# A change to a kernel

A Trainium2 kernel in raw Bass. Each change is traced through the code before it is run; then its result is given, and at the end why.

## The inputs

From the reference program:

~~~python
kernel_name = 'mk_gps_d1_gnn_r8_59c911'
~~~

The reference program's inputs, by name, type and shape:

~~~text
x: float32 [1250, 768]
src: int32 [21250]
dst: int32 [21250]
L0_gnn_norm_g: float32 [768]
L0_gnn_norm_b: float32 [768]
L0_gnn_W1: float32 [768, 768]
L0_gnn_a_src1: float32 [4, 192]
L0_gnn_a_dst1: float32 [4, 192]
L0_gnn_b1: float32 [768]
L0_gnn_W2: float32 [768, 192]
L0_gnn_a_src2: float32 [2, 96]
L0_gnn_a_dst2: float32 [2, 96]
L0_gnn_b2: float32 [192]
L0_gnn_Wu: float32 [960, 768]
L0_gnn_bu: float32 [768]
L0_mix_kqv_w: float32 [2304, 768]
L0_mix_kqv_b: float32 [2304]
L0_mix_proj_w: float32 [768, 768]
L0_mix_proj_b: float32 [768]
L0_mix_w: float32 [12, 32, 64]
L0_ffn_router_w: float32 [8, 768]
L0_ffn_w1: float32 [8, 256, 768]
L0_ffn_w2: float32 [8, 768, 256]
~~~

## The kernel

This version passes the check below. Parts that the changes do not touch are left out, as marked.

~~~python
import math
from contextlib import ExitStack
import concourse.bass as bass
from concourse import mybir
P = 128
def gps_layer(nc, x, src, dst, norm_g, norm_b, W1, a_src1, a_dst1, b1, W2, a_src2, a_dst2, b2, Wu, bu,
              kqvT, kq_b, v_b, projT, proj_b, mix_w, routerT, w1T, w2T, out):
    F32, F32R, BF16 = mybir.dt.float32, mybir.dt.float32r, mybir.dt.bfloat16
    I32, U32, U16, U8 = mybir.dt.int32, mybir.dt.uint32, mybir.dt.uint16, mybir.dt.uint8
    ALU, ACT, AX = mybir.AluOpType, mybir.ActivationFunctionType, mybir.AxisListType
    N, D = x.shape
    NT = -(-N // P)
    T = NT * P
    LAST = N - (NT - 1) * P
    KD = D // P
    HALF = D // 2
    H1, C1 = a_src1.shape
    H2, C2 = a_src2.shape
    MH, HD, M = mix_w.shape
    E, _, FI = w1T.shape
# ... lines 21 to 31 left out
    S2 = C2 + 2
    SO = H2 * S2
    S1 = SO + 1
    NS = 2 * H1 + 2 * H2 * H1
    WX = C1 + 2 + 2 * H2
# ... lines 37 to 41 left out
    with ctx:
        def sb(name, shape, dt=F32):
            return ctx.enter_context(nc.sbuf_tensor("sb_" + name, shape, dt))
        ident, ones = sb("ident", [P, P]), sb("ones", [P, P])
        BW = (2 * KW - 1) * P
        before = sb("before", [P, BW])
# ... lines 48 to 51 left out
        rs1, rs2 = sb("rs1", [P, NT]), sb("rs2", [P, NT])
# ... lines 53 to 55 left out
        row_t = sb("row_t", [P, D])
        row_b = sb("row_b", [P, D])
        b2_r, as2_r, ad2_r = (accb[:, i * H2 * C2:(i + 1) * H2 * C2] for i in range(3))
# ... lines 59 to 63 left out
        KD_ = sb("KD", [P, 3, P])
        gb_c = sb("gb_c", [P, 3, KD])
        eps_c, less_c = sb("eps_c", [P, 1]), sb("less_c", [P, 1])
        scol, a02 = sb("scol", [P, 2 * H1, NT]), sb("a02", [P, H1, NT])
# ... lines 68 to 74 stand in the diff
        of_tokens = sb("of_tokens", [P, 4 * NT, E])
        prob, pm, sel, gate = (of_tokens[:, i * NT:(i + 1) * NT, :] for i in range(4))
        s_all = of_tokens[:, 0:NT * NS // E, :].rearrange("p a e -> p (a e)").rearrange("p (t j) -> p t j", j=NS)
        iota8, iota8i = sb("iota8", [P, E]), sb("iota8i", [P, E], I32)
        warm = sb("warm", [P, 2])
        r10, run = sb("r10", [P, NT]), sb("run", [P, E])
        END = 229344
        BASE = END - 178560 - 8160
        def at(name, off, shape, dt=F32):
            return nc.alloc_sbuf_tensor_at(name, shape, dt, offset=BASE + off)
        EARLY = 178560
# ... lines 86 to 93 left out
        ucol = at("ucol", EARLY + 7680, [P, H1, 2, NT])
# ... lines 95 to 108 left out
        SL = [107840 + i * 2 * W6 for i in range(3)]
        w_hi = [at(f"w_hi{i}", SL[i], [P, KD, HALF], F32R) for i in range(3)]
        w_lo = [at(f"w_lo{i}", SL[i] + W6, [P, KD, HALF], F32R) for i in range(3)]
        w_raw = [at(f"w_raw{i}", SL[i] + W6, [P, KD, HALF]) for i in range(3)]
        TAIL = SL[2] + 2 * W6
# ... lines 114 to 121 left out
        ubuf = [at(f"ubuf{i}", TAIL + 1536 * i, [P, HALF]) for i in range(UR)]
# ... lines 123 to 129 stand in the diff
        w1_t = [at(f"w1_t{i}", SL[2] + 6336 + 3072 * i, [P, KD, P]) for i in range(2)]
# ... lines 131 to 134 left out
        pen = [at(f"pen{i}", TAIL + 5120 + 2560 * i if i < 4 else SL[2] + 2560 * (i - 4), [P, T], BF16) for i in range(NT)]
        u1_row = [at(f"u1_row{h}", 98080 if h == 0 else 10240 * (h - 1), [P, T]) for h in range(H1)]
        u2_row = [at(f"u2_row{h}", 103200 if h == 0 else 10240 * h - 5120, [P, T]) for h in range(H1)]
# ... lines 138 to 143 stand in the diff
        wuoT = at("wuoT", 92960, [P, 2, KD, C2])
        x1T = [at(f"x1T{i}", o, [P, 3, P]) for i, o in enumerate((104320, 105856, 38912))]
        h2 = at("h2", 30720, [P, NT, H2, S2])
        h2_rows = h2[:, :, :, :].rearrange("p t e c -> p t (e c)")
        bias2 = row_b[:, 400:400 + SO]
        a2_row = [at(f"a2_row{h}", 5120 * h, [P, T]) for h in range(H2)]
        u1_row_b = [at(f"u1_row_b{h}", 10240 + 5120 * h, [P, T]) for h in range(H2)]
        u2_row_b = [at(f"u2_row_b{h}", 20480 + 5120 * h, [P, T]) for h in range(H2)]
        o2 = at("o2", 0, [P, NT, H2 * C2])
        x1 = at("x1", 61440, [P, NT, D])
        o2T = [[at(f"o2T{i}{j}", 7680 + 1024 * (2 * i + j), [C2, 2, P], F32R) for j in range(2)] for i in range(2)]
        junk_y = at("junk_y", 105472, [P, D], BF16)
        yrow = [at(f"yrow{i}", 108544 + 3072 * i, [P, D]) for i in range(4)]
        f1_all, f2_all = at("f1_all", 132512, [P, E, KD, FI]), at("f2_all", 12288, [P, E, 2, D])
        NP_ = (2 * N + E * (P - 1)) // P
        NM = 2 * NT + E
        LT0 = 139 + NM
# ... lines 161 to 167 stand in the diff
        mark_g = at("mark_g", 4608, [P, 2 * NT, 3, NP_], BF16)
        spare = [7936]
        def small(name, shape, dt=F32):
            size = 4 if dt != BF16 else 2
            here = spare[0]
# ... lines 173 to 179 stand in the diff
        g2 = small("g2", [P, 2 * NT])
        g_part = [small(f"g_part{i}", [P, 2 * NT], BF16) for i in range(3)]
        beyond, list_f, gates, owner_f = (small(n, [P, NP_]) for n in ("beyond", "list_f", "gates", "owner_f"))
# ... lines 183 to 193 left out
        def dram(name, shape, dt=F32):
# ... lines 195 to 199 left out
        s_d, m_d = dram("s_d", (2 * H1 * NT, P)), dram("m_d", (H1 * 2 * NT, P))
        v_d, b1w2_d = dram("v_d", (D, D)), dram("b1w2_d", (1, WX))
        y_d = dram("y_d", (T, D))
        def row_of(d, k):
            return d.rearrange("(k t) p -> k (t p)", t=NT)[k:k + 1, :].broadcast_to([P, T])
        def sem(name):
            return ctx.enter_context(nc.semaphore(name))
        bank_full = [sem(f"bank_full{i}") for i in range(8)]
        bank_free = [sem(f"bank_free{i}") for i in range(8)]
        consts_in, edges_in, rows_in, router_in = sem("consts_in"), sem("edges_in"), sem("rows_in"), sem("router_in")
# ... lines 210 to 212 left out
        w_hi_done, w_split = sem("w_hi_done"), sem("w_split")
# ... lines 214 to 237 left out
        cnt_done, max_done = sem("cnt_done"), sem("max_done")
        m_done = sem("m_done")
        m_out = [sem(f"m_out{i}") for i in range(H1)]
        u_row_in = [sem(f"u_row_in{i}") for i in range(H1)]
        leak_done, z_done, e_done, p_done, p_used = (sem(n) for n in ("leak_done", "z_done", "e_done", "p_done", "p_used"))
        g_in, g_hi_done, g_split = sem("g_in"), sem("g_hi_done"), sem("g_split")
        mean_done, sq_done, rs3_done = sem("mean_done"), sem("sq_done"), sem("rs3_done")
        y_done, tables_done = sem("y_done"), sem("tables_done")
# ... lines 246 to 252 stand in the diff
        gate_done, send_done = sem("gate_done"), sem("send_done")
# ... lines 254 to 296 left out
        for j, (c, m) in enumerate(Q_MAIN):
            reserve("q", c, m)
            if j and Q_MAIN[j - 1][1] % 2 == 0:
# ... lines 300 to 308 stand in the diff
                if (hf, t) == (0, 1):
# ... lines 310 to 319 left out
        for hf in range(2):
# ... lines 321 to 338 left out
        SPREAD_AT = 5
# ... lines 340 to 378 left out
        def psum(*name):
            return bank[groups[name][0]]
# ... lines 381 to 385 left out
        def finished(eng, *name):
            b, used = groups[name]
            eng.wait_ge(bank_full[b], used + 1)
            return bank[b]
        def evacuated(eng, *name):
            b, used = groups[name]
            eng.wait_ge(bank_free[b], used + 1)
        def evacuated_all(eng, stage):
            last = {}
            for name in order:
                if name[0] == stage:
                    last[groups[name][0]] = name
            for name in last.values():
                evacuated(eng, *name)
        def full(*name):
            return bank_full[groups[name][0]]
        def free(*name):
            return bank_free[groups[name][0]]
# ... lines 404 to 408 left out
        LOADS = [(2, kT, 0, None), (1, kT, 1, None), (0, W1, None, None), (2, vT, None, ("b1w2",)),
# ... lines 410 to 412 left out
        K0, WA, WV, PR, Q0, U0, A0 = 0, 2, 3, 4, 5, 7, 9
# ... lines 414 to 420 stand in the diff
        @block.sync
        def _(sp):
# ... lines 423 to 512 left out
            for h in range(H1):
                sp.dma_start(a_row[h][:, :], row_of(s_d, h)).then_inc(a_in[h], 16)
# ... lines 515 to 525 stand in the diff
            def load_expert(w_all, w, e):
# ... lines 527 to 532 stand in the diff
            for e in range(E):
                load_expert(f2_all, w2T, e)
# ... lines 535 to 540 stand in the diff
        @block.gpsimd
        def _(pool):
# ... lines 543 to 588 left out
            for i in range(NT):
                r = slice(i * P, (i + 1) * P)
                pool.dma_start(cnt[i][:, :], table_rows[0][r, :]).then_inc(cnt_in[i], 16)
            for i in range(NT):
# ... lines 593 to 623 stand in the diff
            nc.gpsimd.iota(cst_i[:, 138:139], pattern=[[0, 1]], base=0, channel_multiplier=1).then_inc(tables_done, 1)
            nc.gpsimd.iota(cst_i[:, 139:139 + 2 * NT], pattern=[[0, 2], [1, NT]], base=0, channel_multiplier=0).then_inc(tables_done, 1)
            nc.gpsimd.iota(cst_i[:, 139 + 2 * NT:LT0], pattern=[[1, E]], base=0, channel_multiplier=0).then_inc(tables_done, 1)
            nc.gpsimd.iota(cst_i[:, LT0:LT0 + E * E], pattern=[[1, E], [-1, E]], base=0, channel_multiplier=0).then_inc(tables_done, 1)
            nc.gpsimd.memset(ones_b[:, :], 1.0).then_inc(tables_done, 1)
            nc.gpsimd.memset(tri[:, :], 1.0).then_inc(tables_done, 1)
# ... lines 630 to 641 stand in the diff
            def fetch_rows(a):
# ... lines 643 to 684 left out
        def split_gain_lo(dve, i):
            dve.wait_ge(w_hi_done, SPLITS.index(i) + 1)
            finished(dve, "wb", i - A0)
            for k in range(KD):
                ins = nc.vector.scalar_tensor_tensor(
                    out=w_lo[SLOT[i]][:, k, :], in0=w_raw[SLOT[i]][:, k, :], scalar=gb_c[:, 0, k:k + 1],
                    in1=w_hi[SLOT[i]][:, k, :].bitcast(F32), op0=ALU.mult, op1=ALU.subtract)
            ins.then_inc(w_split, 1)
# ... lines 693 to 697 left out
        def _(act):
            steps = [0]
            def step(ins):
                steps[0] += 1
                ins.then_inc(act_step, 1)
                act.wait_ge(act_step, steps[0])
# ... lines 704 to 844 left out
            def h1_out(hf, t):
                b = finished(act, "h1", hf, t)
                heads = h1[:, t, 2 * hf:2 * hf + 2, 0:SO].rearrange("p h (e c) -> p h e c", e=H2)
                nc.scalar.activation(heads[:, :, :, 0:C2], b[:, 0:HALF].rearrange("p (h e c) -> p h e c", h=2, e=H2),
                                     ACT.Copy, scale=rs2[:, t:t + 1]).then_inc(free("h1", hf, t), 1)
            def mask(dt, j):
# ... lines 851 to 856 stand in the diff
            weight_rows(0)
# ... lines 858 to 864 left out
            for hf in range(2):
                for t in range(NT):
# ... lines 867 to 874 left out
                    if (hf, t) == (0, 4):
# ... lines 876 to 907 stand in the diff
                for m in range(2):
# ... lines 909 to 918 left out
            for t in range(NT + 1):
# ... lines 920 to 926 left out
                if t:
                    nc.scalar.activation(lrow[:, (t - 1) * P:t * P], finished(act, "lrT", t - 1)[0:EM, 0:P],
                                         ACT.Copy).then_inc(free("lrT", t - 1), 1)
# ... lines 930 to 951 stand in the diff
                        finished(act, "fin", t - 2, 1)
# ... lines 953 to 955 left out
                if t == NT - 1:
                    root(5, slice(0, 6))
# ... lines 958 to 970 stand in the diff
                for h in range(2):
                    b = finished(act, "yT", a, h)
                    nc.scalar.activation(ygT[a % 2][:, 3 * h:3 * h + 3, :], transposed(b, h), ACT.Copy).then_inc(free("yT", a, h), 1)
# ... lines 974 to 984 left out
        def _(dve):
            steps = [0]
            def step(ins):
                steps[0] += 1
                ins.then_inc(dve_step, 1)
                dve.wait_ge(dve_step, steps[0])
# ... lines 991 to 1166 left out
            def masked_max(pen_t, rows_a, hs, dt):
                if maxima[0]:
                    dve.wait_ge(max_done, maxima[0])
                maxima[0] += 1
                for h in hs:
                    if rows_a is a_row and dt == 0:
                        dve.wait_ge(a_in[h], 16)
                    ins = nc.vector.tensor_tensor_reduce(
                        out=junk_m[:, :], in0=rows_a[h][:, :], in1=pen_t[:, :], scale=1.0, scalar=-3e38,
                        op0=ALU.subtract, op1=ALU.max, accum_out=mxc[:, h, dt:dt + 1])
                    step(ins) if h != hs[-1] else ins.then_inc(max_done, 1)
            def leaky_max(heads, h, n):
                mx, mc = mxc[:, h:h + n, :], mcol[:, h:h + n, :]
                step(nc.vector.tensor_tensor(mx, mx, scol[:, heads + h:heads + h + n, :], ALU.add))
                step(nc.vector.scalar_tensor_tensor(out=mc, in0=mx, scalar=SLOPE, in1=mx, op0=ALU.mult, op1=ALU.max))
                sc = scol[:, heads + h:heads + h + n, :]
                step(nc.vector.tensor_tensor(ucol[:, h:h + n, 0, :], sc, mc, ALU.subtract))
                nc.vector.scalar_tensor_tensor(out=ucol[:, h:h + n, 1, :], in0=sc, scalar=SLOPE, in1=mc, op0=ALU.mult,
                                               op1=ALU.subtract).then_inc(m_done, 1)
# ... lines 1186 to 1219 stand in the diff
                    h, st = seq[i]
                    if st == NT - 1:
                        finished(dve, stage, h, nbank - 1)
                    else:
                        dve.wait_ge(p_used, (h0 + h) * (NT - 1) + st + 1)
                def scores(i):
                    h, st = seq[i]
                    g = h0 * NT + i
                    if i >= 3:
                        slot_read(i - 3)
# ... lines 1230 to 1281 stand in the diff
                for dt in range(NT):
# ... lines 1283 to 1296 left out
            def root_begin(tiles):
                dve.wait_ge(sq_done, tiles[-1] + 1)
                roots[0] += 1
                s = slice(tiles[0], tiles[-1] + 1)
# ... lines 1301 to 1308 stand in the diff
                if t:
# ... lines 1310 to 1315 left out
            def over_e(v):
                return v.unsqueeze(2).broadcast_to([P, NT, E])
            step(nc.vector.tensor_tensor(pm[:, :, :], over_e(lgs[:, :, E]), lr[:, NT, 0:E].unsqueeze(1).broadcast_to([P, NT, E]), ALU.mult))
# ... lines 1319 to 1349 stand in the diff
                                         cst[:, P:P + NT].unsqueeze(1).broadcast_to([P, E, NT]), ALU.is_gt))
# ... lines 1351 to 1412 left out
            nc.vector.sem_inc(free("rank"), 1)
# ... lines 1414 to 1453 left out
        def _(pe):
# ... lines 1455 to 1635 left out
                nc.tensor.transpose(b[0:2 * NT, 0:P], ucol[:, h, :, :].rearrange("p k t -> p (k t)"), ident[:, :]).then_inc(full("mT", h), 1)
# ... lines 1637 to 1686 left out
            def aggregate(stage, h0, heads, rhs, stride, nbank, per):
# ... lines 1688 to 1699 stand in the diff
                                ins.then_inc(full(stage, h, i), 1)
                        if st < NT - 1:
                            ins.then_inc(p_used, 1)
            def keep_running(name, n):
# ... lines 1704 to 1710 stand in the diff
                for m in range(2):
# ... lines 1712 to 1749 left out
            for t in range(NT):
                evacuated(pe, "lrT", t)
                ins = nc.tensor.transpose(b[:, t * EM:(t + 1) * EM], lrow[:, t * P:(t + 1) * P], ident[0:EM, 0:EM])
# ... lines 1753 to 1761 stand in the diff
                    evacuated(pe, "o2T", t - 1)
# ... lines 1763 to 1870 left out
~~~

## The check

Each version is built for the chip and then run in the instruction-level simulator with its race detector on. The run must end, and the outputs must be finite and agree with the reference within bounds. A version can fail by a data race, a semaphore race, a deadlock, NaN or inf, wrong values, a read of memory that it has not written, or a refusal by the build. The simulator fills memory that was never written with NaN and refuses most reads of bytes that still belong to an earlier tile.

## Change 1, to the kernel above

~~~diff
--- before.py
+++ after.py
@@ -68,7 +68,7 @@
         mxc, mcol = sb("mxc", [P, H1, NT]), sb("mcol", [P, H1, NT])
         srow = sb("srow", [2 * H1 * NT, P])
         mrow = [sb("mrow", [2 * NT, P]), srow[0:2 * NT, :]]
-        rec = sb("rec", [P, 5])
+        rec = sb("rec", [P, NT])
         EM = E + 2
         rw_raw = sb("rw_raw", [P, KD, EM])
         lr = sb("lr", [P, NT + 1, EM])
@@ -123,7 +123,7 @@
         h1 = at("h1", 61440, [P, NT, H1, S1])
         cnt = [at(f"cnt{i}", SL[0] + 512 + 2560 * i if i < 7 else EARLY + 2560 * (i - 7), [P, T], U16) for i in range(NT)]
         ident_b = junk_d[:, 0:P]
-        a_row = [at(f"a_row{h}", 92960 + 5120 * h if h < 3 else TAIL, [P, T]) for h in range(H1)]
+        a_row = [at(f"a_row{h}", (98080, 103200, 92960, TAIL)[h], [P, T]) for h in range(H1)]
         sc_row = [before[0:NS, 0:512], at("sc_row1", EARLY + 5024, [NS, 512])[:, :], at("sc_row2", EARLY, [NS, 256])[:, :]]
         w2x = at("w2x", SL[2], [P, 2, 4, WX])
         w2_slots = w2x[:, :, :, :].rearrange("p f s n -> p (f s) n")
@@ -138,6 +138,14 @@
         RING = 40960
         vbuf = [at(f"vbuf{i}", RING + 5120 * i, [P, T]) for i in range(2)]
         pbuf = [at(f"pbuf{i}", RING + 10240 + 5120 * i if i < 2 else 92960, [P, T]) for i in range(3)]
+        ahead = at("ahead", 0, [P, KD, T])
+        AHEAD = 2
+        def in_fives(v):
+            return v.rearrange("p (a b) -> p a b", a=5)
+        def leaky_of(g):
+            return ahead[:, 0:5, 512 * g:512 * g + 256] if g < AHEAD else in_fives(vbuf[g % 2][:, :])
+        def weights_of(g):
+            return ahead[:, 0:5, 512 * g + 256:512 * g + 512] if g < AHEAD else in_fives(pbuf[g % 3][:, :])
         DE = D + EM
         wuo_hi, wuo_lo = at("wuo_hi", SL[1], [C2, 2, DE], F32R), at("wuo_lo", 98080, [C2, 2, DE], F32R)
         wuo_raw = at("wuo_raw", 98080, [C2, 2, DE])
@@ -161,7 +169,7 @@
         cst_i, cst = at("cst_i", 92160, [P, 256], I32), at("cst", 93184, [P, 256])
         tri, ones_b = at("tri", 94208, [P, P], BF16), at("ones_b", 94464, [P, P], BF16)
         bal = at("bal", 94816, [P, E])
-        lrow = at("lrow", 40960, [EM, T])
+        lrow = at("lrow", TAIL, [EM, T])
         lgs = of_tokens[:, 2 * NT:4 * NT, :].rearrange("p a e -> p (a e)")[:, 0:NT * EM].rearrange("p (t e) -> p t e", t=NT)
         mark_b = at("mark_b", 98304, [P, NM, P], BF16)
         mark_a, mark_m = at("mark_a", 0, [P, NM, NP_], BF16), at("mark_m", 1536, [P, NM, 2, NP_], BF16)
@@ -173,7 +181,8 @@
             spare[0] += -(-math.prod(shape[1:]) * size // 32) * 32
             return at(name, here, shape, dt)
         sel2, place, pick = small("sel2", [P, 2, NT, E]), small("place", [P, NT, E]), small("pick", [P, 2, NT, E])
-        chosen, full_of, lower = small("chosen", [P, NT, E], BF16), small("full_of", [P, E, NT]), small("lower", [P, E, E])
+        chosen, full_of, lower = small("chosen", [P, NT, E], BF16), small("full_of", [P, E, NT]), at("lower", 95712, [P, E, E])
+        rev = at("rev", 95968, [P, E])
         spot = small("spot", [P, NM])
         spot_i, spot_b, spot_a = (small(n, [P, NM], I32) for n in ("spot_i", "spot_b", "spot_a"))
         tiles_of, base_of, end_of, used_of = (small(n, [P, E]) for n in ("tiles_of", "base_of", "end_of", "used_of"))
@@ -246,7 +255,7 @@
         y_out = [sem(f"y_out{i}") for i in range(4)]
         f_in = sem("f_in")
         logits_done = sem("logits_done")
-        gain_done = sem("gain_done")
+        rec_done = sem("rec_done")
         soft_exp, prob_done, chosen_done = sem("soft_exp"), sem("prob_done"), sem("chosen_done")
         marks_done = sem("marks_done")
         fetch_done, owner_done, outside_done = sem("fetch_done"), sem("owner_done"), sem("outside_done")
@@ -300,9 +309,9 @@
                 reserve("qf", Q_MAIN[j - 1][0], Q_MAIN[j - 1][1] // 2)
             for name in after_q(j):
                 reserve(*name)
-        PEN_AT = {(0, 2): [0], (0, 3): [1], (0, 4): [2], (0, 6): [3], (1, 0): [4, 5], (1, 1): [6, 7], (1, 2): [8, 9]}
-        ROWS_AT = {(1, 5): 0, (1, 6): 1, (1, 8): 2}
-        LESS_AT = {(1, 3): [0], (1, 4): [1, 2], (1, 5): [3], (1, 6): [4, 5], (1, 7): [6], (1, 8): [7, 8], (1, 9): [9]}
+        PEN_AT = {(0, 1): [0], (0, 2): [1], (0, 3): [2], (0, 4): [3], (0, 9): [4, 5], (1, 0): [6, 7], (1, 1): [8, 9]}
+        ROWS_AT = {(1, 3): 0, (1, 6): 1}
+        LESS_AT = {(1, 2): [0, 1], (1, 3): [2, 3], (1, 4): [4, 5], (1, 5): [6, 7], (1, 6): [8, 9]}
         for hf in range(2):
             for t in range(NT):
                 reserve("u", hf, t)
@@ -414,7 +423,7 @@
         SLOT = [slot for slot, w, h, last in LOADS]
         LOADED = [16 * SLOT[:i + 1].count(slot) for i, slot in enumerate(SLOT)]
         SPLITS = [K0, K0 + 1, Q0, Q0 + 1, U0, U0 + 1, A0, A0 + 1]
-        MAX1 = 4 + (H1 - 1) * (NT - 4)
+        HEADS_01, MAX1 = 4 + 2 * (NT - 4), 4 + H1 * (NT - 4)
         ROOTS = [range(6), range(6, NT)]
         K_CONST, N_CONST = 3, 7
         block = ctx.enter_context(nc.Block())
@@ -515,11 +524,14 @@
             load_weights(A0 + 1)
             sp.dma_start(b2_r, b2.broadcast_to([P, H2 * C2])).then_inc(rows_in, 16)
             sp.dma_start(row_b[:, 0:WX], b1w2_d.broadcast_to([P, WX])).then_inc(rows_in, 16)
+            def shift_rows_out(h):
+                sp.wait_ge(m_done, h + 1)
+                sp.dma_start(m_d[2 * h * NT:2 * (h + 1) * NT, :].rearrange("(k t) p -> p k t", k=2), ucol[:, h, :, :],
+                             allow_slow_non_contiguous=True).then_inc(m_out[h], 16)
+            shift_rows_out(2)
             finished(sp, "agg", 0, 4)
             sp.dma_start(wuo_raw[:, :, 0:D], Wu[D:, :].rearrange("(k p) n -> p k n", p=C2)).then_inc(g_in, 16)
-            sp.wait_ge(m_done, H1)
-            sp.dma_start(m_d[2 * (H1 - 1) * NT:2 * H1 * NT, :].rearrange("(k t) p -> p k t", k=2), ucol[:, H1 - 1, :, :],
-                         allow_slow_non_contiguous=True).then_inc(m_out[H1 - 1], 16)
+            shift_rows_out(3)
             finished(sp, "agg", H1 - 1, 4)
             for t in range(NT):
                 sp.dma_start(x1[:, t, :], acc_d[t * P:(t + 1) * P, :]).then_inc(x_in[t], 16)
@@ -527,6 +539,8 @@
                 sp.dma_start(w_all[:, e, :, :], w[e].rearrange("(k p) n -> p k n", p=P)).then_inc(f_in, 16)
             sp.wait_ge(max_done, MAX1 + 2 * NT)
             for e in range(E - 1):
+                if e == 4:
+                    evacuated(sp, "lr")
                 load_expert(f1_all, w1T, e)
             evacuated_all(sp, "agg2")
             load_expert(f1_all, w1T, E - 1)
@@ -535,6 +549,9 @@
             for t in range(NT):
                 evacuated(sp, "fin", t, 0), evacuated(sp, "fin", t, 1)
                 sp.dma_start(out[t * P:t * P + rows(t), :], x1[0:rows(t), t, :]).then_inc(out_sent, 16)
+            for t in range(NT):
+                sp.wait_ge(y_done, t + 1)
+                sp.dma_start(y_d[t * P:(t + 1) * P, :], yrow[t % 4][:, :]).then_inc(y_out[t % 4], 16)
             sp.wait_ge(out_sent, 16 * NT)
             for i in range(2):
                 sp.wait_ge(added_out[i], 16 * NP_)
@@ -593,31 +610,20 @@
                 r = slice(i * P, (i + 1) * P)
                 pool.wait_ge(cnt_in[i], 16)
                 pool.dma_start(cnt[i][:, :], table_rows[1][r, :], accum_op=ALU.add).then_inc(cnt_in[i], 16)
-            pool.wait_ge(w_hi_done, SPLITS.index(A0 + 1) + 1)
-            finished(pool, "wb", 1)
-            i, gain = SLOT[A0 + 1], gb_c[:, 0, :].unsqueeze(2).broadcast_to([P, KD, HALF])
-            nc.gpsimd.tensor_tensor(w_raw[i][:, :, :], w_raw[i][:, :, :], gain, ALU.mult).then_inc(gain_done, 1)
-            pool.wait_ge(gain_done, 1)
-            ins = nc.gpsimd.tensor_tensor(w_lo[i][:, :, :], w_raw[i][:, :, :], w_hi[i][:, :, :].bitcast(F32), ALU.subtract)
-            ins.then_inc(w_split, 1)
-            for h in range(H1):
-                if h == 2:
-                    pool.wait_ge(max_done, NT + NT - 4)
+            for h in range(2):
+                evacuated(pool, "mT", h)
+                pool.dma_start(m_d[2 * h * NT:2 * (h + 1) * NT, :], mrow[h][:, :]).then_inc(m_out[h], 16)
+                pool.wait_ge(m_out[h], 16)
+                if h == 0:
+                    pool.wait_ge(max_done, HEADS_01)
                     pool.dma_start(u1_row[0][:, :], row_of(m_d, 0)).then_inc(u_row_in[0], 16)
                     pool.dma_start(u2_row[0][:, :], row_of(m_d, 1)).then_inc(u_row_in[0], 16)
-                if h < H1 - 1:
-                    evacuated(pool, "mT", h)
-                    pool.dma_start(m_d[2 * h * NT:2 * (h + 1) * NT, :], mrow[h % 2][:, :]).then_inc(m_out[h], 16)
-                if h < H1 - 1:
-                    pool.wait_ge(m_out[h], 16)
             finished(pool, "h1", 1, NT - 1)
+            pool.wait_ge(p_used, AHEAD)
             for h in range(1, H1):
-                if h == H1 - 1:
-                    pool.wait_ge(m_out[h], 16)
+                pool.wait_ge(m_out[h], 16)
                 pool.dma_start(u1_row[h][:, :], row_of(m_d, 2 * h)).then_inc(u_row_in[h], 16)
                 pool.dma_start(u2_row[h][:, :], row_of(m_d, 2 * h + 1)).then_inc(u_row_in[h], 16)
-            pool.wait_ge(g_hi_done, 1)
-            nc.gpsimd.tensor_tensor(wuo_lo[:, :, :], wuo_raw[:, :, :], wuo_hi[:, :, :].bitcast(F32), ALU.subtract).then_inc(g_split, 1)
             evacuated_all(pool, "agg2")
             nc.gpsimd.iota(cst_i[:, 0:P], pattern=[[1, P]], base=0, channel_multiplier=0).then_inc(tables_done, 1)
             nc.gpsimd.iota(cst_i[:, P:P + NT], pattern=[[P, NT]], base=0, channel_multiplier=0).then_inc(tables_done, 1)
@@ -630,12 +636,6 @@
             pool.wait_ge(tables_done, 8)
             nc.gpsimd.affine_select(out=tri[:, :], in_=tri[:, :], compare_op=ALU.is_ge, fill=0.0, base=-1,
                                     pattern=[[1, P]], channel_multiplier=-1).then_inc(tables_done, 1)
-            for t in range(NT):
-                pool.wait_ge(rs3_done, 1 if t in ROOTS[0] else 2)
-                if t >= 4:
-                    pool.wait_ge(y_out[t % 4], 16 * (t // 4))
-                nc.gpsimd.tensor_scalar(yrow[t % 4][:, :], x1[:, t, :], lgs[:, t, E:E + 1], rs2[:, t:t + 1],
-                                        ALU.add, ALU.mult).then_inc(y_done, 1)
             pool.wait_ge(fetch_done, 1)
             for i in range(4):
                 pool.wait_ge(y_out[i], 16 * len(range(i, NT, 4)))
@@ -851,6 +851,22 @@
                 b = finished(act, "pen", dt, j)
                 nc.scalar.activation(pen[dt][:, 640 * j:640 * (j + 1)], b.bitcast(U16)[:, 0:640], ACT.Relu, scale=-BIG,
                                      bias=big[:, 0:1]).then_inc(free("pen", dt, j), 1)
+            def attention_steps(h0, u2_r, row_ready):
+                def leak(i):
+                    g = h0 * NT + i
+                    h, st = i // NT, i % NT
+                    if st == 0:
+                        row_ready(act, h)
+                    if i >= 2:
+                        act.wait_ge(z_done, g - 1)
+                    nc.scalar.activation(leaky_of(g), in_fives(u2_r[h][:, :]), ACT.Identity, bias=a02[:, h, st:st + 1]).then_inc(leak_done, 1)
+                def weights(i):
+                    g = h0 * NT + i
+                    act.wait_ge(z_done, g + 1)
+                    nc.scalar.activation(weights_of(g), weights_of(g), ACT.Exp).then_inc(e_done, 1)
+                return leak, weights
+            first_leak, first_exp = attention_steps(0, u2_row, row_ready_1)
+            second_leak, second_exp = attention_steps(H1, u2_row_b, row_ready_2)
             act.wait_ge(wa_done, 1)
             nc.scalar.activation(wag_hi[:, :, :], wag[:, :, :], ACT.Copy).then_inc(wa_hi_done, 1)
             split_gain_hi(act, A0)
@@ -876,32 +892,34 @@
                         split_gain_hi(act, A0 + 1)
                     if (hf, t) == (0, 5):
                         weight_rows(1)
+                    if (hf, t) == (1, 7):
+                        first_leak(0)
+                    if (hf, t) == (1, 8):
+                        first_leak(1)
+                        first_exp(0)
                     for i in LESS_AT.get((hf, t), ()):
                         nc.scalar.activation(cnt[i][:, :], cnt[i][:, :], ACT.Identity, bias=less_c[:, 0:1]).then_inc(cnt_done, 1)
             def rows_out(stage, k, h, row):
                 for c, (s, w) in enumerate(CHUNKS):
                     b = finished(act, stage, *k, h, c)
                     nc.scalar.activation(row[:, s:s + w], b[:, 0:w], ACT.Copy).then_inc(free(stage, *k, h, c), 1)
-            def attention(h0, heads, u2_r, row_ready, between):
-                seq = [(h, st) for h in range(heads) for st in range(NT)]
-                def leak(i):
-                    h, st = seq[i]
-                    g = h0 * NT + i
-                    if st == 0:
-                        row_ready(act, h)
-                    if i >= 2:
-                        act.wait_ge(z_done, g - 1)
-                    nc.scalar.activation(vbuf[i % 2][:, :], u2_r[h][:, :], ACT.Identity,
-                                         bias=a02[:, h, st:st + 1]).then_inc(leak_done, 1)
-                leak(0)
-                for i in range(len(seq)):
-                    h, st = seq[i]
-                    if i + 1 < len(seq):
+            def attention(begun, h0, heads, leak, weights, between):
+                for i in range(heads * NT):
+                    if begun <= i + 1 < heads * NT:
                         leak(i + 1)
-                    act.wait_ge(z_done, h0 * NT + i + 1)
-                    nc.scalar.activation(pbuf[i % 3][:, :], pbuf[i % 3][:, :], ACT.Exp).then_inc(e_done, 1)
+                    if i > 0 or not h0 == 0:
+                        weights(i)
                     between(i)
-            attention(0, H1, u2_row, row_ready_1, lambda i: None)
+            def sums_out(i):
+                if i - NT in (1, 2, 3):
+                    for k in ((0, 1), (2, 3), (4,))[i - NT - 1]:
+                        b = finished(act, "agg", 0, k)
+                        act.wait_ge(rec_done, k + 1)
+                        pv = b[:, 0:2 * S1].rearrange("p (d c) -> p d c", d=2)
+                        for d in range(2):
+                            ins = nc.scalar.activation(h2_rows[:, 2 * k + d, :], pv[:, d, 0:SO], ACT.Copy, scale=rec[:, 2 * k + d:2 * k + d + 1])
+                        ins.then_inc(free("agg", 0, k), 1)
+            attention(AHEAD, 0, H1, first_leak, first_exp, sums_out)
             act.wait_ge(g_in, 16)
             act.wait_ge(router_in, 16)
             for k in range(2):
@@ -930,22 +948,27 @@
                 if t == SPREAD_AT:
                     rows_out("uR2", (0,), 0, u1_row_b[0])
                     rows_out("uR2", (1,), 0, u2_row_b[0])
+                    act.wait_ge(max_done, MAX1 + NT)
+                if t in (SPREAD_AT + 2, SPREAD_AT + 3):
+                    second_leak(t - SPREAD_AT - 2)
             nc.scalar.activation(lr[:, 0:NT, :], finished(act, "lr")[:, 0:NT * EM].rearrange("p (t e) -> p t e", t=NT),
                                  ACT.Copy).then_inc(free("lr"), 1)
-            act.wait_ge(max_done, MAX1 + NT)
             def rows_between(i):
                 if i in (2, 3):
                     rows_out("uR2", (i - 2,), 1, (u1_row_b, u2_row_b)[i - 2][1])
-            attention(H1, H2, u2_row_b, row_ready_2, rows_between)
+            attention(2, H1, H2, second_leak, second_exp, rows_between)
             def squares(t):
                 evacuated(act, "fin", t, 0), evacuated(act, "fin", t, 1)
                 if t:
                     act.wait_ge(sq_done, t)
                 nc.scalar.activation(junk_y[:, :], x1[:, t, :], ACT.Square, bias=lgs[:, t, E:E + 1],
                                      accum_out=mv3[:, t, 1:2]).then_inc(sq_done, 1)
-            def rows_away(t):
-                act.wait_ge(y_done, t + 1)
-                nc.scalar.dma_start(y_d[t * P:(t + 1) * P, :], yrow[t % 4][:, :]).then_inc(y_out[t % 4], 16)
+            def normal_rows(t):
+                act.wait_ge(rs3_done, 1 if t in ROOTS[0] else 2)
+                if t >= 4:
+                    act.wait_ge(y_out[t % 4], 16 * (t // 4))
+                nc.scalar.activation(yrow[t % 4][:, :], x1[:, t, :], ACT.Identity, scale=rs2[:, t:t + 1],
+                                     bias=a02[:, 0, t:t + 1]).then_inc(y_done, 1)
             for t in range(NT + 1):
                 if t < NT:
                     if t >= 2:
@@ -958,13 +981,13 @@
             squares(NT - 1)
             root(6, slice(6, NT))
             nc.scalar.activation(warm[:, 0:1], eps_c[:, :], ACT.Exp)
-            for t in range(6):
-                rows_away(t)
+            for t in range(4):
+                normal_rows(t)
             act.wait_ge(logits_done, 1)
-            nc.scalar.activation(prob[:, :, :], prob[:, :, :], ACT.Exp).then_inc(soft_exp, 1)
+            nc.scalar.activation(prob[:, :, :], pm[:, :, :], ACT.Exp).then_inc(soft_exp, 1)
             nc.scalar.activation(warm[:, 1:2], eps_c[:, :], ACT.Silu)
-            for t in range(6, NT):
-                rows_away(t)
+            for t in range(4, NT):
+                normal_rows(t)
             def turned_rows(a):
                 if a >= 2:
                     finished(act, "F", a - 2)
@@ -1186,34 +1209,57 @@
             for dt in range(4):
                 evacuated(dve, "pen", dt, 0), evacuated(dve, "pen", dt, 1)
                 masked_max(pen[dt], a_row, range(H1), dt)
+                if dt == 2:
+                    split_gain_lo(dve, A0 + 1)
+            def bias_of_layer():
+                dve.wait_ge(rows_in, 112)
+                evacuated(dve, "wb", 0), evacuated(dve, "wb", 1)
+                step(nc.vector.tensor_tensor(row_t[:, 0:HALF], row_t[:, 0:HALF], row_t[:, HALF:D], ALU.add))
+                step(nc.vector.tensor_tensor(row_t[:, 0:C1], row_t[:, 0:C1], row_t[:, C1:HALF], ALU.add))
+                of_layer = bias2.rearrange("p (e c) -> p e c", e=H2)
+                step(nc.vector.tensor_tensor(of_layer[:, :, 0:C2], row_t[:, 0:C1].rearrange("p (e c) -> p e c", e=H2),
+                                             row_b[:, 0:C1].rearrange("p (e c) -> p e c", e=H2), ALU.add))
+                step(nc.vector.tensor_tensor(of_layer[:, :, C2:S2], run[:, 0:2 * H2].rearrange("p (e j) -> p e j", e=H2),
+                                             row_b[:, C1 + 2:WX].rearrange("p (e j) -> p e j", e=H2), ALU.add))
+                of_heads = b2_r.rearrange("p (e c) -> p e c", e=H2)
+                step(nc.vector.tensor_tensor(of_heads, of_heads, of_layer[:, :, 0:C2], ALU.add))
+            bias_of_layer()
+            def all_maxima():
+                dve.wait_ge(max_done, maxima[0])
             def max_row_out(h):
                 b = finished(dve, "mT", h)
-                if h >= 2:
-                    dve.wait_ge(m_out[h - 2], 16)
-                nc.vector.tensor_copy(mrow[h % 2][:, :], b[0:2 * NT, 0:P]).then_inc(free("mT", h), 1)
-            for dt in range(4, NT):
-                evacuated(dve, "pen", dt, 0), evacuated(dve, "pen", dt, 1)
-                masked_max(pen[dt], a_row, (0, 1), dt)
-            dve.wait_ge(max_done, NT)
-            leaky_max(H1, 0, 1), leaky_max(H1, 1, 1)
-            for dt in range(4, NT):
-                if dt == 7:
-                    max_row_out(0), max_row_out(1)
-                masked_max(pen[dt], a_row, (2,), dt)
-            dve.wait_ge(max_done, NT + NT - 4)
-            leaky_max(H1, 2, 1)
+                nc.vector.tensor_copy(mrow[h][:, :], b[0:2 * NT, 0:P]).then_inc(free("mT", h), 1)
+            def head_maxima(h, tiles):
+                for dt in tiles:
+                    evacuated(dve, "pen", dt, 0), evacuated(dve, "pen", dt, 1)
+                    masked_max(pen[dt], a_row, (h,), dt)
+            head_maxima(0, (4, 5)), head_maxima(1, (4, 5))
+            head_maxima(0, (6, 7, 8, 9))
+            all_maxima()
+            leaky_max(H1, 0, 1)
+            head_maxima(1, (6, 7))
+            max_row_out(0)
+            head_maxima(1, (8, 9))
+            all_maxima()
+            leaky_max(H1, 1, 1)
+            head_maxima(2, (4, 5))
+            max_row_out(1)
+            head_maxima(2, (6, 7, 8))
             def between_first(i):
+                if i == -1:
+                    head_maxima(2, (9,))
                 if i == 0:
-                    max_row_out(2)
-                if i == 1:
-                    bias_of_layer()
-                if i % 3 == 2 and i < 18:
-                    masked_max(pen[4 + i // 3], a_row, (3,), 4 + i // 3)
+                    all_maxima()
+                    leaky_max(H1, 2, 1)
+                if i % 3 == 2 and 0 < i < 18:
+                    head_maxima(3, (4 + i // 3,))
                 if i == 18:
-                    dve.wait_ge(max_done, MAX1)
+                    all_maxima()
                     leaky_max(H1, 3, 1)
             def between_second(i):
-                pass
+                if i == H2 * NT - 1:
+                    dve.wait_ge(g_hi_done, 1)
+                    nc.vector.tensor_tensor(wuo_lo[:, :, :], wuo_raw[:, :, :], wuo_hi[:, :, :].bitcast(F32), ALU.subtract).then_inc(g_split, 1)
             def attention(h0, heads, row_ready, u1_r, stride, chans, out_rows, added, stage, nbank, per, between):
                 seq = [(h, st) for h in range(heads) for st in range(NT)]
                 def slot_read(i):
@@ -1230,52 +1276,69 @@
                     if st == 0:
                         row_ready(dve, h)
                     dve.wait_ge(leak_done, g + 1)
-                    nc.vector.scalar_tensor_tensor(out=pbuf[i % 3][:, :], in0=u1_r[h][:, :], scalar=scol[:, h, st:st + 1],
-                                                   in1=vbuf[i % 2][:, :], op0=ALU.add, op1=ALU.max).then_inc(z_done, 1)
+                    nc.vector.scalar_tensor_tensor(out=weights_of(g), in0=in_fives(u1_r[h][:, :]), scalar=scol[:, h, st:st + 1],
+                                                   in1=leaky_of(g), op0=ALU.add, op1=ALU.max).then_inc(z_done, 1)
                 def bank_out(h, i):
                     b = finished(dve, stage, h, i)
                     pv = b[:, 0:per * stride].rearrange("p (d c) -> p d c", d=per)
-                    step(nc.vector.reciprocal(rec[:, 0:per], pv[:, :, chans]))
+                    of_bank = slice(per * i, per * (i + 1))
+                    if stage == "agg" and h == 0:
+                        nc.vector.reciprocal(rec[:, of_bank], pv[:, :, chans]).then_inc(rec_done, 1)
+                        return
+                    if stage == "agg" and h == 1:
+                        evacuated(dve, stage, 0, i)
+                    step(nc.vector.reciprocal(rec[:, of_bank], pv[:, :, chans]))
                     for d in range(per):
                         ins = nc.vector.scalar_tensor_tensor(
-                            out=out_rows(h, per * i + d), in0=pv[:, d, 0:chans], scalar=rec[:, d:d + 1],
+                            out=out_rows(h, per * i + d), in0=pv[:, d, 0:chans], scalar=rec[:, per * i + d:per * i + d + 1],
                             in1=added(h, per * i + d), op0=ALU.mult, op1=ALU.add)
                         step(ins) if d < per - 1 else ins.then_inc(free(stage, h, i), 1)
                     evacuated(dve, stage, h, i)
                 soon = max(0, 2 * nbank - 8)
                 out_at = {1: range(soon), 2: range(soon, (soon + nbank + 1) // 2), 3: range((soon + nbank + 1) // 2, nbank)}
                 scores(0)
+                between(-1)
                 for i in range(len(seq)):
                     h, st = seq[i]
-                    early = h > 0 and st == 1
+                    early = h > 0 and st == 1 or (h0 == 0 and i == 0)
                     if i + 1 < len(seq) and not early:
                         scores(i + 1)
                     dve.wait_ge(e_done, h0 * NT + i + 1)
-                    nc.vector.scalar_tensor_tensor(out=pbuf[i % 3][:, :], in0=pbuf[i % 3][:, :], scalar=2.0,
-                                                   in1=cnt[st][:, :], op0=ALU.min, op1=ALU.mult).then_inc(p_done, 1)
+                    w = weights_of(h0 * NT + i)
+                    nc.vector.scalar_tensor_tensor(out=w, in0=w, scalar=2.0, in1=in_fives(cnt[st][:, :]),
+                                                   op0=ALU.min, op1=ALU.mult).then_inc(p_done, 1)
                     for k in out_at.get(st, ()) if h else ():
                         bank_out(h - 1, k)
                     if early:
                         scores(i + 1)
                     between(i)
-                for k in range(nbank):
-                    bank_out(heads - 1, k)
+                if stage == "agg2":
+                    for k in range(nbank):
+                        bank_out(heads - 1, k)
             dve.wait_ge(cnt_done, NT)
-            def bias_of_layer():
-                dve.wait_ge(rows_in, 112)
-                step(nc.vector.tensor_tensor(row_t[:, 0:HALF], row_t[:, 0:HALF], row_t[:, HALF:D], ALU.add))
-                step(nc.vector.tensor_tensor(row_t[:, 0:C1], row_t[:, 0:C1], row_t[:, C1:HALF], ALU.add))
-                of_layer = bias2.rearrange("p (e c) -> p e c", e=H2)
-                step(nc.vector.tensor_tensor(of_layer[:, :, 0:C2], row_t[:, 0:C1].rearrange("p (e c) -> p e c", e=H2),
-                                             row_b[:, 0:C1].rearrange("p (e c) -> p e c", e=H2), ALU.add))
-                step(nc.vector.tensor_tensor(of_layer[:, :, C2:S2], run[:, 0:2 * H2].rearrange("p (e j) -> p e j", e=H2),
-                                             row_b[:, C1 + 2:WX].rearrange("p (e j) -> p e j", e=H2), ALU.add))
             attention(0, H1, row_ready_1, u1_row, S1, SO, lambda h, t: h2_rows[:, t, :],
-                      lambda h, t: h2_rows[:, t, :] if h else bias2, "agg", 5, 2, between_first)
-            step(nc.vector.tensor_copy(scol[:, 0:2 * H2, :].rearrange("p (j e) t -> p j e t", e=H2),
-                                       h2[:, :, :, C2:S2].rearrange("p t e j -> p j e t")))
+                      lambda h, t: h2_rows[:, t, :], "agg", 5, 2, between_first)
+            def last_head(k, cols, last):
+                pv = psum("agg", H1 - 1, k)[:, 0:2 * S1].rearrange("p (d c) -> p d c", d=2)
+                for d in range(2):
+                    t = 2 * k + d
+                    ins = nc.vector.scalar_tensor_tensor(
+                        out=h2[:, t, :, cols], in0=pv[:, d, 0:SO].rearrange("p (e c) -> p e c", e=H2)[:, :, cols], scalar=rec[:, t:t + 1],
+                        in1=h2[:, t, :, cols], op0=ALU.mult, op1=ALU.add)
+                    ins.then_inc(free("agg", H1 - 1, k), 1) if last and d else step(ins)
+            for k in range(5):
+                b = finished(dve, "agg", H1 - 1, k)
+                step(nc.vector.reciprocal(rec[:, 2 * k:2 * k + 2], b[:, 0:2 * S1].rearrange("p (d c) -> p d c", d=2)[:, :, SO]))
+                last_head(k, slice(C2, S2), False)
+            of_scores = bias2.rearrange("p (e c) -> p e c", e=H2)[:, :, C2:S2].rearrange("p e j -> p j e")
+            step(nc.vector.tensor_tensor(scol[:, 0:2 * H2, :].rearrange("p (j e) t -> p j e t", e=H2),
+                                         h2[:, :, :, C2:S2].rearrange("p t e j -> p j e t"),
+                                         of_scores.unsqueeze(3).broadcast_to([P, 2, H2, NT]), ALU.add))
             nc.vector.tensor_scalar(a02[:, 0:H2, :], scol[:, 0:H2, :], SLOPE, None, ALU.mult).then_inc(dots_done, 1)
             step(nc.vector.memset(h2[:, :, :, C2:S2], 1.0))
+            for k in range(5):
+                last_head(k, slice(0, C2), True)
+                evacuated(dve, "agg", H1 - 1, k)
             for h in range(H2):
                 for c in range(3):
                     evacuated(dve, "aR", h, c)
@@ -1301,8 +1364,17 @@
                 nc.vector.tensor_scalar(nt1[:, s], mv3[:, s, 1], 1.0 / D, EPS, ALU.mult, ALU.add).then_inc(var_done, 1)
             def root_end(tiles):
                 inv_std_end(rs2, slice(tiles[0], tiles[-1] + 1))
-                nc.vector.tensor_copy(a02[:, 0, tiles[0]:tiles[-1] + 1], rs2[:, tiles[0]:tiles[-1] + 1]).then_inc(rs3_done, 1)
+                s = slice(tiles[0], tiles[-1] + 1)
+                nc.vector.tensor_tensor(a02[:, 0, s], rs2[:, s], lgs[:, s, E], ALU.mult).then_inc(rs3_done, 1)
+            def constants():
+                dve.wait_ge(tables_done, 9)
+                step(nc.vector.tensor_copy(cst[:, 0:LT0 + E * E], cst_i[:, 0:LT0 + E * E]))
+                of_pair = cst[:, LT0:LT0 + E * E].rearrange("p (e o) -> p e o", e=E)
+                step(nc.vector.tensor_scalar(lower[:, :, :], of_pair, 0.0, None, ALU.is_gt))
+                step(nc.vector.tensor_scalar(rev[:, :], iota8[:, :], -1.0, float(E), ALU.mult, ALU.add))
             for t in range(NT + 1):
+                if t == 4:
+                    constants()
                 if t < NT:
                     lo_part(o2T[t % 2][1][:, :, :], psum("o2T", t)[0:C2, 0:2 * P].rearrange("p (k t) -> p k t", k=2),
                             o2T[t % 2][0][:, :, :], "o2T", t)
@@ -1319,31 +1391,25 @@
             step(nc.vector.tensor_tensor(prob[:, :, :], lgs[:, :, 0:E], pm[:, :, :], ALU.add))
             step(nc.vector.tensor_tensor(prob[:, :, :], prob[:, :, :], over_e(rs2[:, :]), ALU.mult))
             step(nc.vector.tensor_reduce(out=r10[:, :], in_=prob[:, :, :], op=ALU.max, axis=AX.X))
-            nc.vector.tensor_tensor(prob[:, :, :], prob[:, :, :], over_e(r10[:, :]), ALU.subtract).then_inc(logits_done, 1)
-            dve.wait_ge(tables_done, 9)
-            step(nc.vector.tensor_copy(cst[:, 0:LT0 + E * E], cst_i[:, 0:LT0 + E * E]))
-            of_pair = cst[:, LT0:LT0 + E * E].rearrange("p (e o) -> p e o", e=E)
-            step(nc.vector.tensor_scalar(lower[:, :, :], of_pair, 0.0, None, ALU.is_gt))
+            nc.vector.tensor_tensor(pm[:, :, :], prob[:, :, :], over_e(r10[:, :]), ALU.subtract).then_inc(logits_done, 1)
+            dve.wait_ge(logits_done, 1)
             tok, iota_t, of_tile = cst[:, 138:139], cst[:, 0:NP_], cst[:, 139:LT0]
+            rank = rev[:, :].unsqueeze(1).broadcast_to([P, NT, E])
+            one, two = sel2[:, 0, :, :], sel2[:, 1, :, :]
+            step(nc.vector.scalar_tensor_tensor(out=one, in0=pm[:, :, :], scalar=0.0, in1=rank, op0=ALU.is_ge, op1=ALU.mult))
+            step(nc.vector.tensor_reduce(out=r10[:, :], in_=one, op=ALU.max, axis=AX.X))
+            step(nc.vector.tensor_tensor(one, rank, over_e(r10[:, :]), ALU.is_equal))
+            step(nc.vector.scalar_tensor_tensor(out=gate[:, :, :], in0=one, scalar=-3.0e38, in1=pm[:, :, :], op0=ALU.mult, op1=ALU.add))
+            step(nc.vector.tensor_reduce(out=r10[:, :], in_=gate[:, :, :], op=ALU.max, axis=AX.X))
+            step(nc.vector.tensor_tensor(two, gate[:, :, :], over_e(r10[:, :]), ALU.is_ge))
+            step(nc.vector.tensor_tensor(two, two, rank, ALU.mult))
+            step(nc.vector.tensor_reduce(out=r10[:, :], in_=two, op=ALU.max, axis=AX.X))
+            step(nc.vector.tensor_tensor(two, rank, over_e(r10[:, :]), ALU.is_equal))
+            nc.vector.tensor_tensor(chosen[:, :, :], one, two, ALU.add).then_inc(chosen_done, 1)
             dve.wait_ge(soft_exp, 1)
             step(nc.vector.tensor_reduce(out=r10[:, :], in_=prob[:, :, :], op=ALU.add, axis=AX.X))
             step(nc.vector.reciprocal(r10[:, :], r10[:, :]))
             nc.vector.tensor_tensor(prob[:, :, :], prob[:, :, :], over_e(r10[:, :]), ALU.mult).then_inc(prob_done, 1)
-            dve.wait_ge(prob_done, 1)
-            idx = iota8[:, :].unsqueeze(1).broadcast_to([P, NT, E])
-            left = prob
-            for k in range(2):
-                one = sel2[:, k, :, :]
-                step(nc.vector.tensor_reduce(out=r10[:, :], in_=left[:, :, :], op=ALU.max, axis=AX.X))
-                step(nc.vector.tensor_tensor(one, left[:, :, :], over_e(r10[:, :]), ALU.is_lt))
-                step(nc.vector.scalar_tensor_tensor(out=one, in0=one, scalar=64.0, in1=idx, op0=ALU.mult, op1=ALU.add))
-                step(nc.vector.tensor_reduce(out=r10[:, :], in_=one, op=ALU.min, axis=AX.X))
-                step(nc.vector.tensor_tensor(one, idx, over_e(r10[:, :]), ALU.is_equal))
-                if k == 0:
-                    step(nc.vector.scalar_tensor_tensor(out=pm[:, :, :], in0=one, scalar=-4.0, in1=prob[:, :, :],
-                                                        op0=ALU.mult, op1=ALU.add))
-                    left = pm
-            nc.vector.tensor_tensor(chosen[:, :, :], sel2[:, 0, :, :], sel2[:, 1, :, :], ALU.add).then_inc(chosen_done, 1)
             b = finished(dve, "pos")
             totals = b[:, NT * E:(NT + 1) * E]
             step(nc.vector.tensor_tensor(full_of[:, :, :], totals.unsqueeze(2).broadcast_to([P, E, NT]),
@@ -1688,12 +1754,12 @@
                 for h in range(heads):
                     for st in range(NT):
                         pe.wait_ge(p_done, (h0 + h) * NT + st + 1)
-                        score = pbuf[(h * NT + st) % 3]
+                        score = weights_of((h0 + h) * NT + st)
                         for dt in range(NT):
                             i, d = dt // per, dt % per
                             b = take(pe, stage, h, i) if st == 0 and d == 0 else psum(stage, h, i)
                             v = rhs(st, h)
-                            ins = nc.tensor.matmul(b[:, d * stride:d * stride + v.shape[-1]], score[:, dt * P:(dt + 1) * P],
+                            ins = nc.tensor.matmul(b[:, d * stride:d * stride + v.shape[-1]], score[:, dt // 2, dt % 2 * P:(dt % 2 + 1) * P],
                                                    v, start=st == 0 and d == 0,
                                                    stop=st == NT - 1, skip_group_check=True)
                             if st == NT - 1 and d == per - 1:
@@ -1704,7 +1770,6 @@
                 b = take(pe, *name)
                 for _ in range(n):
                     nc.tensor.transpose(b[:, 0:P], ident[:, :], ident[:, :])
-            keep_running(("agg", 0, 0), 40)
             aggregate("agg", 0, H1, lambda st, h: h1[:, st, h, :], S1, 5, 2)
             pe.wait_ge(g_in, 16)
             for k in range(2):
@@ -1753,9 +1818,10 @@
             ins.then_inc(full("lr"), 1)
             spread_shifts(1)
             aggregate("agg2", H1, H2, lambda st, h: h2[:, st, h, 0:C2 + 1], S2, 2, 5)
-            evacuated_all(pe, "agg2")
             pe.wait_ge(g_split, 1)
             for t in range(NT + 1):
+                if t in (0, 5):
+                    evacuated(pe, "agg2", H2 - 1, t // 5)
                 if t < NT:
                     transposes(("o2T", t), lambda j: o2[:, t, j * C2:(j + 1) * C2], 2, C2)
                 if t:
~~~

### Trace

1. Hunks in order.
- `rec` grows from 5 to NT=10 columns, 20 bytes per partition.
- `a_row` offsets are permuted over 92960, 98080, 103200 and TAIL.
- `ahead` at byte 0 holds steps 0 and 1. `leaky_of` and `weights_of` pick it or the ring.
- `lrow` moves from 40960 to TAIL. `lower` moves to 95712, and `rev` is new at 95968.
- `gain_done` becomes `rec_done`. PEN_AT, ROWS_AT, LESS_AT, HEADS_01 and MAX1 change.
- sp sends shift rows 2 and 3, waits for `lr` at e==4, and sends `y_d`.
- pool loses the gain split, the `wuo_lo` subtract, mT 2 and the yrow work.
- act starts two leaks early in each stage, evacuates agg head 0 and makes yrow.
- dve reorders maxima, splits A0+1, moves the bias, splits the last head, makes `wuo_lo`, moves the constants and rewrites top-2.
- pe reads five-row weights, drops the warming, and waits for agg2 by bank.

2. Sizes. `b[:, 0:HALF]` as 2 heads × 2 × C2, with D=768, gives C2=96, so S2=98, SO=196, S1=197. `h2` takes 7840 bytes, 30720..38560, clear of x1T2 at 38912. A pair of agg columns is 394 floats, within one 512-float bank.

3. `ahead`. Row pitch is 5120 bytes. Step 0 uses columns 0..255 and 256..511; step 1 uses 512..767 and 768..1023, rows 0..4. Do the later u rows collide? `u1_row[1]` starts at 0 and the others follow up to 30720. Pool waits `p_used, AHEAD`=2, reached when the matmuls of st=0 and st=1 have completed, and those follow z and p of both steps. The loads cannot come sooner.

4. The older contents of bytes 0..30720 are not printed; the shape [P, KD, T] suggests transposed tokens for h1. Leak 0 is at (1,7) and touches tile columns 0,1; z(0) touches 2,3; leak 1 at (1,8) touches 4,5; z(1) touches 6,7. Each is behind the matching h1 tile if act has passed `h1_out` of t=7 by (1,8). The exact place of `h1_out` in the loop is left out.

5. Does the early leak block act for ever? It needs `u_row_in[0]`, so pool needs mT 0 evacuated, m_out[0]=16 and max_done 16. Four full rounds, six for head 0 and six for head 1 give 4+12=16. mT 0 is placed at (1,3), mT 1 at (1,6), and cnt tiles 8 and 9 are finished at (1,6). All precede (1,7), and dve needs no act work after (1,6) to reach count 16. `max_row_out(1)` needs PE at (1,6) only. No cycle.

6. `a_row[2]` shares 92960 with `pbuf[2]`, first written by z(2). Head 2's last maximum is in `between(-1)`, and `all_maxima()` runs in `between(0)`; `scores(2)` is issued at i=1. `u1_row[0]` and `u2_row[0]` cover a_row 0 and 1, free at count 16. Head 3 at TAIL is read through i=17 (dt=9), and MAX1=4+24=28 agrees.

7. Ring walk. Act at i=0 issues nothing; at i=1 leak(2) waits z_done 1, then weights(1). Dve: scores(0), e_done 1, p(0), scores(1), then i=1 scores(2). At i=3 p_done 4 follows e_done 4. PE uses `weights_of((h0+h)*NT+st)`, and tile dt=9 is row 4, columns 128..255, which is right in both layouts. The second stage has g=40.., agreeing on all three engines. The last step is g=59.

8. Head 0 sums. At i=11 dve makes reciprocals 0 and 1, rec_done 2; act waits 1 and 2, scales and frees. At i=12 banks 2,3 follow, at i=13 bank 4. Could PE's head 1 starve? It waits for head 0 banks, freed by act after weights(11), which needs z_done 12 from `scores(11)`, issued at i=10. `scores(12)` asks for `finished agg 0 4`, complete; `scores(13)` asks for p_used 10, which follows act's frees. It moves on. Dve and act read a bank one after the other through `rec_done`, so no bank conflict. Head 1 overwrites rec only after `evacuated(dve, stage, 0, i)`.

9. Shift rows: sp sends head 2 after m_done 3 (`between_first(0)`) and head 3 after m_done 4 (i=18). Pool waits m_out[2] and m_out[3] before each load. Head 3's row is first needed by leak(30) and scores(30), issued at i=29.

10. Bias. h2 no longer holds `bias2`. Its C2 part goes into `b2_r`; softmax weights sum to one, so that is equal provided stage two still adds `b2_r`, whose call is left out. The score columns are added in `of_scores`, [P,2,H2,NT]. rows_in 112 is awaited. The sources `run` and `row_t` have hidden writers, now read sooner behind the `wb` evacuations.

11. `split_gain_lo(dve, A0 + 1)` waits w_hi_done 8, from act at (0,4). Pens 0..2 come at (0,1)..(0,3), and none of that needs dve work that stands after this split. The slot list and the order inside the body are left out; the question stays partly open.

12. Last head: reciprocal of a pair, score columns first, the rest later with the free. Columns C2:S2 are set to 1.0 after scol has read them, and `slice(0, C2)` never touches them. PE can take these banks only after that, and dve waits for aR afterwards, so no loop.

13. `lrow` ends at 163136+5120=168256, exactly where pen[0] starts. Its old place was vbuf[0], which `second_leak(0)` now writes, so the move is needed. The loads of w1 experts over TAIL wait for `evacuated(sp, "lr")`. `max_done, MAX1 + NT` at t=5 comes after uR2 head 0, which itself follows those maxima.

14. `wuo_lo`: dve at i=19 waits g_hi_done, set before act's second stage; PE waits g_split after its aggregate. PE then waits agg2 bank t//5, covering o2 tiles 0..4 and 5..9.

15. Constants at t=4 wait tables_done 9 from pool, which waits only agg2. `lower` ends at 95968 where `rev` begins; both leave the o2T range 7680..11776, live then.

16. Top-2: pm's maximum is 0, `is_ge` marks it, rank=E−idx prefers the lower index, −3e38 removes it, and the second pick is alike. `gate` overlaps lgs in floats 240..259 of `of_tokens`. Are they still read? `normal_rows` reads a02, with a02=rs2·lgs from `root_end`; squares are past. Act reads pm and writes prob while dve only reads pm.

17. yrow: act waits y_out for t>=4; sp sends t in order after y_done. The out loop before it waits only for fin. No cycle in the printed lines.

18. No fault follows from the printed lines. The riskiest access is `ahead` over bytes 0..30720; `pool.wait_ge(p_used, AHEAD)` closes its far end, and act's place in the h1 loop the near one. The open points are pen[4] at (0,9) and the unseen readers of moved data. A pass is the forecast, with a race as the next candidate.

Verdict before the run: it passes the check (chance of passing: 75 in 100).

### Result

The version passed the check. It also gave the right result on a Trainium2 chip.

## Why change 1 passed

A near version read memory that it had not written, or went out of bounds:

~~~text
RuntimeError: Attempt to read data for sbuf tensor o2T10_169 (id: 169) accessed memory that's potentially conflicting with
  - lower_193 (line 84, 
~~~

From that version to this one:

~~~diff
--- before.py
+++ after.py
@@ -182,8 +182,8 @@
             return at(name, here, shape, dt)
         sel2, place, pick = small("sel2", [P, 2, NT, E]), small("place", [P, NT, E]), small("pick", [P, 2, NT, E])
-        chosen, full_of, lower = small("chosen", [P, NT, E], BF16), small("full_of", [P, E, NT]), small("lower", [P, E, E])
+        chosen, full_of, lower = small("chosen", [P, NT, E], BF16), small("full_of", [P, E, NT]), at("lower", 95712, [P, E, E])
+        rev = at("rev", 95968, [P, E])
         spot = small("spot", [P, NM])
         spot_i, spot_b, spot_a = (small(n, [P, NM], I32) for n in ("spot_i", "spot_b", "spot_a"))
-        rev = small("rev", [P, E])
         tiles_of, base_of, end_of, used_of = (small(n, [P, E]) for n in ("tiles_of", "base_of", "end_of", "used_of"))
         g2 = small("g2", [P, 2 * NT])
~~~

The easiest place to break is `constants()`, called at `if t == 4:` inside the final tile loop, because it writes `lower` and `rev` while the o2T operands are in use. Those start at 7680, 1024 bytes each, up to 11776.

With E=8 and NT=10, `small` starts at 7936. `sel2` takes 640 bytes, `place` 320, `pick` 640, `chosen` 160 and `full_of` 320, so the near version's `lower` sat at 10016..10272. `o2T10` is 9728..10752. The message names exactly this pair, `o2T10` read against `lower`; the message as printed does not name the reader, and both PE and dve's `lo_part` use that tensor on odd tiles. The near `rev`, by the same sum at 10784..10816, lay in `o2T11`.

The passing version has `at("lower", 95712, [P, E, E])` and `at("rev", 95968, [P, E])`, together 95712..96000. That lies past `cst` (ends 94208), `ones_b` (94720) and `bal` (94848), and before `mark_b` at 98304. It does lie in `pbuf[2]` (92960..98080), but `dve.wait_ge(tables_done, 9)` follows pool's `evacuated_all(pool, "agg2")`, so the last weights have been read. The other `small` tensors that the printed dve code writes come after the loop. The rule, that bytes still belonging to a tensor in use may not be overwritten, comes from the check and the message.

The trace in hindsight. Step 15 reached the deciding placement: `lower` and `rev` meet at 95968, outside the o2T range "7680..11776, live then". It gave no sum for the old place, and step 18 ranked `ahead` as the riskiest access instead; the near run points to step 15.

Recounted: HEADS_01 = 16, MAX1 = 28, `lrow` 163136..168256, `h2` 7840 bytes.

Steps 4 and 11 rested on left-out lines (the place of `h1_out`, the slot list and the order inside the body), steps 10 and 14 partly so. The pass settles these doubts for the simulated run, and the chip run gave the right result too.

To carry over. When a computation is moved earlier into a loop, add up the byte ranges of its outputs and compare them with every operand that loop keeps in use; a scratch address that was safe after the loop may not be safe inside it.
